# Dilated-grid attention, then 5x5 neighbourhood attention, with batch and group normalisation

A Trainium2 kernel in raw Bass, and a series of changes to it. Each change is traced through the code, then its result is given.

The first stage runs 64 units of strided pixels, peeled at both ends and two per trip of a hardware loop, with `up` selecting one of two buffers. In each unit PE projects and multiplies, ACT copies PSUM results out and takes exponentials, Pool expands keys and adds the residual, and DVE subtracts maxima and normalises. The second stage takes eight heads over 5x5 shifts. DVE, Pool and ACT write products into a ring of four tiles, PE sums score tiles into bank 0, and ACT copies each pair of score sums into `sc`. Counting semaphores such as `proj_copied`, `ring_summed` and `sc_copied` order the engines, and DMA semaphores rise by 16 per transfer.

## The inputs

The reference program's inputs, by name, type and shape:

~~~text
x: float32 [16, 64, 56, 56]
L0_conv_bn_gamma: float32 [64]
L0_conv_bn_beta: float32 [64]
L0_conv_bn_mean: float32 [64]
L0_conv_bn_var: float32 [64]
L0_conv_qk_w: float32 [128, 64]
L0_conv_v_w: float32 [64, 64]
L1_conv_w_out: float32 [64, 64]
L1_conv_b_out: float32 [64]
~~~

## The kernel

This version passes the check below. Parts that the changes do not touch are left out, as marked.

~~~python
from contextlib import ExitStack
import concourse.bass as bass
from concourse import mybir
F32 = mybir.dt.float32
ALU = mybir.AluOpType
ACT = mybir.ActivationFunctionType
AX_X = mybir.AxisListType.X
P = 128
B, C, H, W = 16, 64, 56, 56
HW = H * W
BP = B // 2
BANK = 512
WS = 7
NI = H // WS
S = WS * WS
SP = 64
ROWS = SP + S
ELT = 4 * S
UT = 2 * ELT
HEADS_R = 8
HEADS_T = HEADS_R // 2
UNITS = BP * NI
VW, VN = 48, 34
ATT_SCALE = 16 ** -0.5
BN_EPS = 1e-6
GN_EPS = 1e-5
CHUNKS = 7
STATS_UNIT = 6
STATS_OF = [range(CHUNKS + (BP - 1) * CHUNKS * q // (4 * STATS_UNIT), CHUNKS + (BP - 1) * CHUNKS * (q + 1) // (4 * STATS_UNIT))
            for q in range(4 * STATS_UNIT)]
PEEL = STATS_UNIT + 1
PAIRS_OF_TURN = [slice(0, 1), slice(1, BP), slice(0, BP)]
KS = 5
R = 2
RG = 8
GR = H // RG
HR = GR + 2 * R
WP = W + 2 * R
HALO = HR * WP
SR = GR + R
BELOW = SR * WP
PIX = GR * W
LH = 8
HD = C // LH
NK = KS * KS
CH = HD // 2
HALF_PLANE = [(dy, dx) for dy in (2, 1) for dx in range(-2, 3)] + [(0, 2), (0, 1)]
HALF_PLANE.insert(6, (0, 0))
ALL_SHIFTS = [(dy, dx) for dy in range(-2, 3) for dx in range(-2, 3)]
def slot_of(dy, dx):
    return (dy + R) * KS + dx + R
def mirrored_columns(dx):
    return max(0, dx), max(0, -dx), W - abs(dx)
S_TILES = len(HALF_PLANE)
SQUARE = HALF_PLANE.index((0, 0))
GROUPS = 4
GROUP = P // GROUPS
TILE = GROUPS * PIX
STORES = 16 * GROUPS * CH
CONSTS, ROOM = 2053, 51151
ROW = W + 2 * R
LINE = R * ROW + BP * H * ROW
ZEROS = LINE // 12
STRIP = GR * ROW
SPREADS = 16 * GROUPS * GROUPS
SUB_PARTS = KS
MAX_MAPS = [(t, slot_of(sign * dy, sign * dx)) for t, (dy, dx) in enumerate(HALF_PLANE) for sign in (1, -1)
            if sign == 1 or (dy, dx) != (0, 0)]
MAX_STEPS = len(MAX_MAPS) - 1
MAX_FROM = 20
QUADS = 5
S_RING, V_RING = 4, 4
W_BANKS = 2
RECIPROCAL_AT = 25
SCALE_AT = [1, 3]
SHARE_AT = [[8, 11, 14], [17, 19, 21, 23]]
POOL_SHARE = [[(13, 16, 18), (13, 17, 21, 22)]] * (LH - 1) + [[range(18, NK), range(15, NK)]]
LATE = (LH - 1, 1)
def pieces_of(kind):
    return GROUPS + 1 if kind == "s" else CH + 2
def t_dy(t):
    return HALF_PLANE[t][0]
def vector_order():
    order = []
    for n in range(2 * S_TILES):
        order.append(("score", 0, n // 2, n % 2))
        order += [("max", 0, m) for m in range(MAX_STEPS) if 2 * MAX_MAPS[m + 1][0] + 7 == n]
    order += [("max", 0, m) for m in range(MAX_STEPS) if 2 * MAX_MAPS[m + 1][0] + 7 >= 2 * S_TILES]
    for j in range(LH):
        order += [("sub", j, m) for m in range(SUB_PARTS)]
        own = [("value", j, half, k) for half in range(2) for k in range(NK) if k not in POOL_SHARE[j][half]]
        for n, step in enumerate(own):
            if n == len(own) - RECIPROCAL_AT:
                order.append(("reciprocal", j))
            order.append(step)
            if j < LH - 1:
                order += [("max", j + 1, m) for m in range(MAX_STEPS)
                          if n == min(len(own) - 1, MAX_FROM + m * (len(own) - MAX_FROM) // (MAX_STEPS - 2))]
    return order + [("norm",) + LATE]
def pool_order():
    order = []
    for j in range(1, LH + 1):
        own = [[("value", j - 1, half, k) for k in POOL_SHARE[j - 1][half]] for half in range(2)]
        if j == LH:
            order += [("scale", j - 2, 0), ("scale", j - 2, 1)] + own[0] + own[1] + [("scale", LH - 1, 0)]
            break
        for n, (t, a) in enumerate((t, a) for t in range(S_TILES) for a in range(2)):
            if j > 1 and n in SCALE_AT:
                order.append(("scale", j - 2, SCALE_AT.index(n)))
            order.append(("score", j, t, a))
            for half in range(2):
                if n in SHARE_AT[half]:
                    order.append(own[half][SHARE_AT[half].index(n)])
    return order
VECTOR_ORDER, TILE_ORDER = vector_order(), pool_order()
POOL_ORDER = [step for step in TILE_ORDER if step[0] != "score" or step[2] != SQUARE]
RING_ORDER = [step for step in VECTOR_ORDER if step[0] == "score"] + [step for step in TILE_ORDER if step[0] != "scale"]
SQUARE_AT = {step: n for n, step in enumerate(step for step in TILE_ORDER if step not in POOL_ORDER)}
POOL_AT = {step: n for n, step in enumerate(step for step in POOL_ORDER if step[0] != "scale")}
V_ORDER = [step for step in VECTOR_ORDER if step[0] == "value"]
RING_AT = {step: n for n, step in enumerate(RING_ORDER)}
V_AT = {step: n for n, step in enumerate(V_ORDER)}
AT_FIRST = [("s", 0, 0), ("s", 0, 1), ("s", 1, 0), ("s", 1, 1), ("v", 0, 0), ("v", 0, 1)]
LATER = [("s", j, a) for j in range(2, LH) for a in range(2)] + [("v", j, a) for j in range(1, LH) for a in range(2)]
GROUP_ORDER = [0, 2, 1, 3]
EARLY = len(GROUP_ORDER) // 2
def s_buf(j, a):
    return 2 * (j % 2) + a
def merge_orders():
    SUM_LAG = 1.0
    TOTAL = 0.8
    LOADING, FIRST_LOADS = 40.0, {("s", 0): 0.0, ("s", 1): 32.0, ("v", 0): 48.0}
    TIMES = {"max": 0.58, "sub": 2.25, "reciprocal": 2.65}
    engine_of, time_of, needs, lag_of = {}, {}, {}, {}
    todo = {"dve": list(VECTOR_ORDER), "pool": list(POOL_ORDER), "pe": [], "act": []}
    def add(eng, step, time, after, lag=0.1):
        engine_of[step], time_of[step], needs[step], lag_of[step] = eng, time, [a for a in after if a], lag
        if eng in ("pe", "act"):
            todo[eng].append(step)
    def last_of(j, half):
        return [s for s in V_ORDER + RING_ORDER if s[:3] == ("value", j, half)]
    for n, step in enumerate(RING_ORDER):
        kind, j = step[:2]
        freed = ("sum", RING_ORDER[n - S_RING]) if n >= S_RING else None
        if kind == "score":
            columns = TILE
            after = [freed, ("pixels", "s", j, step[3], pieces_of("s") - 1)]
            if n < 2 * S_TILES:
                add("dve", step, 0.15 + 1.04e-3 * columns, after)
            elif step[2] == SQUARE:
                add("act", step, 1.55, after, 0.3)
            else:
                add("pool", step, 0.15 + (1.7 if t_dy(step[2]) == 0 else 2.2 if HALF_PLANE[step[2]][1] == 0 else 1.82) * 1e-3 * columns, after)
        else:
            add("pool", step, 3.0, [freed, ("pixels", "v", j, step[2], CH + 1), ("exp", j, step[3] // KS)])
    for n, step in enumerate(V_ORDER):
        add("dve", step, 1.76, [("sum", V_ORDER[n - V_RING]) if n >= V_RING else None, ("weight", n),
                               ("pixels", "v", step[1], step[2], CH + 1)])
        add("act", ("weight", n), 0.48, [("exp", step[1], step[3] // KS), V_ORDER[n - W_BANKS] if n >= W_BANKS else None])
    for j in range(LH):
# ... lines 161 to 178 left out
        add("pe", ("fold", j), 1.0, [("parts", j), ("sub", j, SUB_PARTS - 1)])
        for k in range(4 * QUADS, NK):
            add("pe", ("total", j, k), TOTAL, [("exp", j, k // KS), ("total", j, k - 1) if k > 4 * QUADS else ("fold", j)])
        cleared = [("total", j - 2, NK - 1)] if j >= 2 else []
        if j >= 2:
            cleared += [("weight", n) for n, v in enumerate(V_ORDER) if v[1] == j - 2][-1:]
            cleared += [s for s in RING_ORDER if s[:2] == ("value", j - 2)][-1:]
        add("act", ("borders", j), 1.0, cleared)
        for t in range(S_TILES):
            before = ("copy", j, t - 1) if t else ("copy", j - 1, S_TILES - 1) if j else None
            for a in range(2):
                n = RING_AT[("score", j, t, a)]
                add("pe", ("sum", ("score", j, t, a)), 0.85 + (0.1 + 0.095 * t_dy(t) if t_dy(t) else 0),
                    [("score", j, t, a), before, ("sum", RING_ORDER[n - 1]) if n else None], SUM_LAG if j else 0.1)
            add("act", ("copy", j, t), (1 if HALF_PLANE[t] == (0, 0) else 2) * 0.5,
                [("sum", ("score", j, t, 1)), ("borders", j)], 0.4 if j else 0.1)
    for j in range(LH):
        for half in range(2):
            before = ("evict", j, 0) if half else ("parts", j)
# ... lines 198 to 243 left out
ORDERS = merge_orders()
def build(nc, x, bn_gamma, bn_beta, bn_mean, bn_var, qk_w, v_w, w_out, b_out, out):
    x1_dram = nc.dram_tensor("x1_dram", (2 * C, BP, HW), F32).ap()
    x1_flat = nc.dram_tensor("x1_wide_dram", (1, 2 * C * LINE + R * ROW), F32).ap()
    x1_lines = x1_flat[0:1, 0:2 * C * LINE].rearrange("o (p n) -> p (o n)", p=2 * C)
    x1_wide = x1_lines[:, R * ROW:].rearrange("p (bp h w) -> p bp h w", bp=BP, h=H)
    attn_dram = nc.dram_tensor("attn_dram", (2, C, BP, RG, PIX), F32).ap()
# ... lines 251 to 253 left out
    with ExitStack() as ctx:
        def sem(name):
            return ctx.enter_context(nc.semaphore(name))
        consts = ctx.enter_context(nc.sbuf_tensor("consts", [P, CONSTS], F32))
        arena = ctx.enter_context(nc.sbuf_tensor("arena", [P, ROOM], F32))
        PS = ctx.enter_context(nc.psum_tensor("PS", [P, 8, BANK], F32))
# ... lines 260 to 396 left out
        def unit_pixels(u):
            off = (u // NI) * HW + (u % NI) * W
            first = arena[:, off:off + 1] if isinstance(u, int) else arena[:, bass.ds(off, 1)]
            return bass.AP(first.tensor, first.offset, [list(first.ap[0]), [1, NI], [NI * W, WS], [NI, WS]])
        def of_pair(t, u):
            return t[:, u // NI:u // NI + 1] if isinstance(u, int) else t[:, bass.ds(u // NI, 1)]
        def residue(buf, e, r):
            return buf[:, e * ELT + r:e * ELT + r + 4 * (SP - 1) + 1:4]
        score_banks = 2, 3
        qk_bank = 4
        def by_tile(t):
            return t.rearrange("p (j i) -> p i j", i=2)
        def units(eng, unit, peel=1, tail=1):
            for u in range(peel):
                unit(u, u % 2, u == 0, False)
            with eng.Fori(0, (UNITS - tail - peel) // 2) as i:
                unit(peel + 2 * i, peel % 2, False, False)
                unit(peel + 1 + 2 * i, 1 - peel % 2, False, False)
            for u in range(peel + (UNITS - tail - peel) // 2 * 2, UNITS):
                unit(u, u % 2, False, u == UNITS - 1)
        def await_ring_tile(eng, step):
            n = RING_AT[step]
            if n < 2 * S_TILES:
                eng.wait_ge(dve_score, n + 1)
            elif step in SQUARE_AT:
                eng.wait_ge(square_made, SQUARE_AT[step] + 1)
            else:
                eng.wait_ge(pool_tile, POOL_AT[step] + 1)
        def await_scores_made(eng, j, a):
            await_ring_tile(eng, ("score", j, S_TILES - 1, a))
            if j:
                await_ring_tile(eng, ("score", j, SQUARE, a))
        def await_half_made(eng, j, half):
            eng.wait_ge(v_made, 1 + max(n for n, step in enumerate(V_ORDER) if step[:3] == ("value", j, half)))
            if POOL_SHARE[j][half]:
                await_ring_tile(eng, ("value", j, half, POOL_SHARE[j][half][-1]))
        def await_half_summed(eng, j, half):
            eng.wait_ge(v_summed, 1 + max(n for n, step in enumerate(V_ORDER) if step[:3] == ("value", j, half)))
            if POOL_SHARE[j][half]:
                eng.wait_ge(ring_summed, 1 + RING_AT[("value", j, half, POOL_SHARE[j][half][-1])])
        def await_room_for_half(eng, j, half):
            if j:
                eng.wait_ge(o_stored[half], STORES * j)
        def score_operands(step):
            _, j, t, a = step
            dy, dx = HALF_PLANE[t]
            X = xs_halves[s_buf(j, a)]
            tile = ring[RING_AT[step] % S_RING]
            here, there = X[:, :, 0:GR, R:R + W], X[:, :, dy:dy + GR, R + dx:R + dx + W]
            if dx == -1:
                here, there = there, here
            return tile.rearrange("p (g h w) -> p g h w", g=GROUPS, h=GR), here, there
# ... lines 449 to 451 left out
        def over_channels(weight):
            return weight.rearrange("p (h w) -> p h w", w=W).unsqueeze(1).to_broadcast([P, CH, GR, W])
        def by_channel(tile):
            return tile.rearrange("p (c h w) -> p c h w", c=CH, h=GR)
        @block.sync
        def _(sp):
            sp.dma_start(xs[:, 0, :], x_rows[:, 0, :]).then_inc(x_loaded[0], 16)
            sp.wait_ge(w_zeroed, 1)
            for b2 in range(2):
                rows = slice(b2 * C, (b2 + 1) * C)
                sp.dma_start(w_nat[b2][:, rows], qk_w).then_inc(par_loaded, 16)
                sp.dma_start(w_nat[2][rows, rows], v_w).then_inc(par_loaded, 16)
                sp.dma_start(w_nat[3][rows, rows], w_out).then_inc(par_loaded, 16)
# ... lines 465 to 471 left out
            sp.dma_start(x1_flat[0:1, 2 * C * LINE:], zeros[0:1, 0:R * ROW]).then_inc(edges_stored, 16)
            def store_x1(bp):
                sp.dma_start(x1_dram[:, bp, :], xs[:, bp, :]).then_inc(x1_stored[bp > BP // 2], 16)
            def widen_x1(u):
# ... lines 476 to 480 left out
            def load_for_scores(j, a, g, loaded):
                n = s_buf(j, a)
                for c in range(CH):
                    off = (g // 2 * C + j * HD + a * CH + c) * LINE + (R + BP // 2 * (g % 2) * H) * ROW
                    at = x1_flat[0:1, off:off + 1]
                    src = bass.AP(at.tensor, at.offset, [[STRIP, GROUP], [1, BELOW]])
                    dst = xs_halves[n][c * GROUP:(c + 1) * GROUP, g].rearrange("p h w -> p (h w)")
                    sp.dma_start(dst, src).then_inc(loaded[n], 16)
            def load_for_values(j, a):
                for b2 in range(2):
                    off = (b2 * C + j * HD + a * CH) * LINE
                    at = x1_flat[0:1, off:off + 1]
                    src = bass.AP(at.tensor, at.offset, [[STRIP, C], [LINE, CH], [1, HALO]])
                    dst = xv[b2 * C:(b2 + 1) * C, a * CH:(a + 1) * CH].rearrange("p c h w -> p c (h w)")
                    sp.dma_start(dst, src).then_inc(xv_loaded[a], 16)
# ... lines 496 to 533 left out
            for bp in range(BP // 2 + 1, BP):
                for u in range(bp * NI, (bp + 1) * NI):
                    widen_x1(u)
                if bp < BP - 1:
                    store_x1(bp)
            sp.wait_ge(x1_widened[1], 16 * NI * (BP // 2 - 1))
            for j in range(2):
                for a in range(2):
                    for g in GROUP_ORDER[EARLY:]:
                        load_for_scores(j, a, g, xs_loaded)
                if j == 0:
                    store_x1(BP - 1)
                    for a in range(2):
                        sp.wait_ge(xs_loaded[s_buf(0, a)], 16 * EARLY * CH)
            sp.wait_ge(x1_stats, UNITS)
            for a in range(2):
                load_for_values(0, a)
            sp.wait_ge(x1_stored[1], 16 * (BP // 2 - 1))
            def reload_x1(bp):
                sp.dma_start(x1_in[bp], x1_dram[:, bp, :]).then_inc(x1_reloaded[bp], 16)
            def reload_early():
                for a in range(2):
                    await_scores_made(sp, LH - 1, a)
                sp.wait_ge(total_done, LH - 1)
                sp.wait_ge(weight_placed, V_AT[V_ORDER[-1]] + 1 - sum(step[1] == LH - 1 for step in V_ORDER))
                for half in range(2):
                    await_half_made(sp, LH - 2, half)
                for bp in range(early_pairs):
                    reload_x1(bp)
# ... lines 563 to 571 left out
            for half in range(2):
                sp.wait_ge(o_stored[half], STORES * LH)
            for bp in range(BP):
                if bp >= early_pairs:
# ... lines 576 to 582 left out
        def _(pool):
# ... lines 584 to 590 left out
            nc.gpsimd.memset(slot_mask, 1.0).then_inc(masks_ready, 1)
            pool.wait_ge(masks_ready, 1)
            nc.gpsimd.affine_select(out=ident, in_=ident, compare_op=ALU.not_equal, fill=1.0, base=0,
                                    pattern=[[-1, P]], channel_multiplier=1)
# ... lines 595 to 605 left out
            nc.gpsimd.affine_select(out=slots, in_=slots, compare_op=ALU.is_ge, fill=0.0, base=0,
                                    pattern=[[-16, 4], [-64, 2]], channel_multiplier=1).then_inc(masks_ready, 1)
            pool.wait_ge(masks_ready, 2)
            for n in range(2):
                nc.gpsimd.affine_select(out=row_sel[:, n * C:(n + 1) * C], in_=row_sel[:, n * C:(n + 1) * C],
# ... lines 611 to 614 left out
            nc.gpsimd.affine_select(out=slots, in_=slots, compare_op=ALU.is_ge, fill=0.0, base=15,
                                    pattern=[[16, 4], [64, 2]], channel_multiplier=-1).then_inc(masks_ready, 1)
            pool.wait_ge(masks_ready, 3)
            nc.gpsimd.tensor_tensor(head_mask, slots[:, :, 0], slots[:, :, 1], ALU.add)
            for u in range(2):
# ... lines 620 to 628 left out
            i.then_inc(bufs_zeroed, 1)
            pool.wait_ge(bufs_zeroed, 1)
            for u in range(2):
                for e in range(2):
# ... lines 633 to 635 left out
            def expand_keys(k, up):
                b2, e = k // 2, k % 2
                for r in range(2):
                    keys = residue(qk_sb[up][b2], e, 2 + r)[:, 0:S]
                    i = nc.gpsimd.tensor_tensor(k_bd[k][:, r], keys.unsqueeze(1).to_broadcast([P, HEADS_T, S]),
                                                head_mask.unsqueeze(2).to_broadcast([P, HEADS_T, S]), ALU.mult)
                i.then_inc(kbd_ready, 1)
            def add_residual(u, up):
                pool.wait_ge(res_ready, 2 * u + 2)
                v = unit_pixels(u)
                nc.gpsimd.tensor_tensor(v, v, res[up].rearrange("p (i a c) -> p i a c", i=NI, a=WS),
                                        ALU.add).then_inc(added, 1)
            def unit(u, up, first, last):
                for k in range(4):
                    if k % 2 == 0:
                        pool.wait_ge(proj_copied, 3 * u + k + 1)
                    if not first:
                        pool.wait_ge(s_done, 4 * u + k - 3)
                    expand_keys(k, up)
                    if k == 1 and not (isinstance(u, int) and u < 2):
                        add_residual(u - 2, up)
            units(pool, unit, peel=2)
            add_residual(UNITS - 2, 0)
            add_residual(UNITS - 1, 1)
            def room_in_ring(step):
                if RING_AT[step] >= S_RING:
                    pool.wait_ge(ring_summed, RING_AT[step] + 1 - S_RING)
            def score_product(step):
                _, j, t, a = step
                if t == 0:
                    pool.wait_ge(xs_ready[s_buf(j, a)], j // 2 + 1)
                room_in_ring(step)
                tile, x_part, by = score_operands(step)
                nc.gpsimd.tensor_tensor(tile, x_part, by, ALU.mult).then_inc(pool_tile, 1)
            def value_product(step):
                _, j, half, k = step
                pool.wait_ge(xv_ready[half], j + 1)
                pool.wait_ge(lexp_done, SUB_PARTS * j + k // KS + 1)
                room_in_ring(step)
                tile = by_channel(ring[RING_AT[step] % S_RING][:, 0:CH * PIX])
# ... lines 676 to 679 left out
            def scale_half(j, half):
                pool.wait_ge(evicted, 2 * j + half + 1)
                pool.wait_ge(lden_spread, SPREADS * (j + 1))
                nc.gpsimd.tensor_tensor(o_loc[half], o_loc[half], lden_of_rows, ALU.mult).then_inc(out_scaled, 1)
            for step in POOL_ORDER:
# ... lines 685 to 691 left out
        def _(act):
# ... lines 693 to 702 left out
            def gather(u, up):
                nc.scalar.activation(tok[up].rearrange("p (i a c) -> p i a c", i=NI, a=WS), unit_pixels(u),
                                     ACT.Identity, bias=of_pair(t_bias, u), scale=of_pair(t_scale, u)
                                     ).then_inc(tok_ready, 1)
            def copy_qk(u, up, b2):
                act.wait_ge(qk_done, u + 1)
                nc.scalar.activation(qk_sb[up][b2][:, 0:UT], PS[:, qk_bank + b2, 0:UT], ACT.Copy).then_inc(proj_copied, 1)
            def copy_v(u, up):
                act.wait_ge(v_done, u + 1)
                nc.scalar.activation(v_ch[up][:, :, :, 0:S], PS[:, 0, 0:UT].rearrange("p (e s r) -> p e r s", e=2, r=4),
                                     ACT.Relu).then_inc(proj_copied, 1)
            def place_values(u, up, e):
                act.wait_ge(vtr_done, u + 1)
                groups = PS[:, 1, e * 2 * P:(e + 1) * 2 * P].rearrange("p (g n) -> p g n", n=16)
                for h in range(2):
                    rows = slice(h * SP, h * SP + S)
                    i = nc.scalar.activation(v_bd[up][e][rows, :, h * 16:h * 16 + 16], groups[rows], ACT.Copy)
                i.then_inc(vbd_ready, 1)
            def exponentials(n, k):
                act.wait_ge(sub_done, n + 1)
                nc.scalar.activation(probs[k][:, :, 0:S], probs[k][:, :, 0:S], ACT.Exp,
                                     scale=ATT_SCALE).then_inc(exp_done, 1)
            def copy_transposed(n, k, ready=True):
                act.wait_ge(pt_done, n + 1)
                if not (isinstance(n, int) and n < 2):
                    act.wait_ge(pv_done, n - 1)
                nc.scalar.activation(probs_T[k % 2][:, :, 0:ROWS], PS[:, 7, :].rearrange("p (j n) -> p j n", j=4)[:, :, 0:ROWS],
                                     ACT.Copy).then_inc(pt_copied, 1)
            gather(0, 0)
            copy_qk(0, 0, 0)
            copy_v(0, 0)
            copy_qk(0, 0, 1)
            gather(1, 1)
            def unit(u, up, first, last):
                for k in range(4):
                    n = 4 * u + k
                    if k == 2 and not last:
                        copy_qk(u + 1, 1 - up, 0)
                    if not (first and k == 0):
                        copy_transposed(n - 1, (k - 1) % 4)
                    exponentials(n, k)
                    if k < 2:
                        place_values(u, up, k)
                    elif k == 2 and not last:
                        copy_v(u + 1, 1 - up)
                    elif not last:
                        copy_qk(u + 1, 1 - up, 1)
                    if k == 3 and not (isinstance(u, int) and (u == STATS_UNIT or u + 2 >= UNITS)):
                        gather(u + 2, up)
                if isinstance(u, int) and u == STATS_UNIT:
                    group_roots(1)
                    nc.scalar.preload_act_table(ACT.Exp)
                    act.wait_ge(affine_ready, 2)
                    gather(u + 2, up)
            units(act, unit, peel=PEEL, tail=3)
            copy_transposed(4 * UNITS - 1, 3)
            group_roots(2)
            nc.scalar.preload_act_table(ACT.Exp)
            act.wait_ge(row_par_ready, 1)
            def normalise_pixels(kind, j, a, piece):
                X = xs_halves[s_buf(j, a)] if kind == "s" else xv[:, a * CH:(a + 1) * CH]
                if piece < GROUPS:
                    if kind == "s":
                        n = GROUP_ORDER[piece]
                        if piece == 0 and j < 2:
                            act.wait_ge(xs_early[s_buf(j, a)], 16 * CH * EARLY)
                        elif piece == (EARLY if j < 2 else 0):
                            act.wait_ge(xs_loaded[s_buf(j, a)], 16 * CH * (EARLY + GROUPS * (j // 2)))
                        scale, bias = (par_s[:, m, 2 * j + a, n:n + 1] for m in range(2))
                    else:
# ... lines 773 to 788 left out
                if end == 1:
                    i.then_inc(xs_ready[s_buf(j, a)] if kind == "s" else xv_ready[a], 1)
            PIXEL_ORDER = [step[1:4] for step in ORDERS["act"] if step[0] == "pixels" and step[4] == GROUPS - 1]
            def clear_borders(j):
                if j >= 2:
                    act.wait_ge(total_done, j - 1)
                    for half in range(2):
                        if POOL_SHARE[j - 2][half]:
                            await_ring_tile(act, ("value", j - 2, half, POOL_SHARE[j - 2][half][-1]))
                for dx in (-2, -1, 1, 2):
                    slots = sorted(slot_of(-dy, -dx) for dy, x in HALF_PLANE if x == dx)
# ... lines 800 to 804 left out
            def copy_scores(j, t):
                dy, dx = HALF_PLANE[t]
                act.wait_ge(ring_summed, RING_AT[("score", j, t, 1)] + 1)
                src = PS[:, 0, 0:(GR + dy) * W].rearrange("p (h w) -> p h w", w=W)
                dst = sc[j % 2][:, slot_of(dy, dx), :].rearrange("p (h w) -> p h w", w=W)
                i = nc.scalar.activation(dst, src[:, dy:dy + GR], ACT.Copy)
                if (dy, dx) != (0, 0):
                    to, at, width = mirrored_columns(dx)
                    dst = sc[j % 2][:, slot_of(-dy, -dx), :].rearrange("p (h w) -> p h w", w=W)
                    i = nc.scalar.activation(dst[:, :, to:to + width], src[:, 0:GR, at:at + width], ACT.Copy)
                i.then_inc(sc_copied, 1)
            def square(step):
                _, j, t, a = step
                act.wait_ge(xs_ready[s_buf(j, a)], j // 2 + 1)
                act.wait_ge(ring_summed, RING_AT[step] + 1 - S_RING)
                tile, pixels, _ = score_operands(step)
                nc.scalar.activation(tile, pixels, ACT.Square).then_inc(square_made, 1)
            def seed_max(j):
                act.wait_ge(sc_copied, j * S_TILES + MAX_MAPS[0][0] + 1)
                if j:
                    act.wait_ge(lden_done, j)
                nc.scalar.activation(smax, sc[j % 2][:, MAX_MAPS[0][1], :], ACT.Copy).then_inc(lmax_seeded, 1)
            def exponentials_of_part(j, m):
                act.wait_ge(lsub_done, SUB_PARTS * j + m + 1)
                v = sc[j % 2][:, m * KS:(m + 1) * KS, :].rearrange("p k n -> p (k n)")
                nc.scalar.activation(v, v, ACT.Exp).then_inc(lexp_done, 1)
            def place_weight(n):
                _, j, _, k = V_ORDER[n]
# ... lines 833 to 866 left out
        def _(dve):
            steps = [0]
            def step(i):
                steps[0] += 1
                i.then_inc(st, 1)
                dve.wait_ge(st, steps[0])
            def group_stats(stage, turn, chunks):
                b0, b1 = PAIRS_OF_TURN[turn].start, PAIRS_OF_TURN[turn].stop
                mean, var = mean_var[:, b0:b1, 0], mean_var[:, b0:b1, 1]
                g_m, g_d, g_s, tmp = (t[:, b0:b1] for t in (g_mean, g_dev, g_std, t_tmp))
                paired = PS[:, 1, b0:b1]
                if stage == 0:
                    for bp in range(b0, b1):
                        i = nc.vector.bn_aggr(mean_var[:, bp, :], chunk_stats[:, bp * chunks * 6:(bp + 1) * chunks * 6])
                    step(i)
                    nc.vector.tensor_copy(tmp, mean).then_inc(gn_in, 1)
                elif stage == 1:
                    dve.wait_ge(gn_out, 2 * turn + 1)
                    step(nc.vector.tensor_copy(g_m, paired))
                    step(nc.vector.tensor_tensor(g_d, mean, g_m, ALU.subtract))
                    step(nc.vector.tensor_tensor(g_s, g_d, g_d, ALU.mult))
                    nc.vector.tensor_tensor(tmp, g_s, var, ALU.add).then_inc(gn_in, 1)
                elif stage == 2:
                    dve.wait_ge(gn_out, 2 * turn + 2)
                    nc.vector.tensor_scalar(g_s, paired, GN_EPS, None, ALU.add).then_inc(sq_in, 1)
                else:
                    dve.wait_ge(sq_out, turn + 2)
                    step(nc.vector.reciprocal(g_rstd[:, b0:b1], g_d))
                    return nc.vector.scalar_tensor_tensor(out=g_bias[:, b0:b1], in0=g_m, scalar=-1.0,
                                                          in1=g_rstd[:, b0:b1], op0=ALU.mult, op1=ALU.mult)
            def stats(chunks):
                for n in chunks:
                    if n % CHUNKS == 0:
                        dve.wait_ge(x_loaded[n // CHUNKS], 16)
                    w = HW // CHUNKS
                    i = nc.vector.bn_stats(chunk_stats[:, 6 * n:6 * n + 6],
                                           xs[:, n // CHUNKS, n % CHUNKS * w:(n % CHUNKS + 1) * w])
                return i
            def affine(i, pairs):
                step(i)
                nc.vector.tensor_scalar(t_scale[:, pairs], g_rstd[:, pairs], bn_inv, None, ALU.mult)
                nc.vector.tensor_scalar(t_bias[:, pairs], g_bias[:, pairs], bn_inv, bn_off, ALU.mult,
                                        ALU.add).then_inc(affine_ready, 1)
            step(stats(range(CHUNKS)))
            dve.wait_ge(par_loaded, 16 * 16)
            dve.wait_ge(masks_ready, 3)
            nc.vector.tensor_scalar(bn_off, par[:, 3:4], BN_EPS, None, ALU.add).then_inc(wT_ready, 1)
            dve.wait_ge(w_transposed, 1)
            nc.vector.tensor_copy(w_T_all, PS[:, 1, :]).then_inc(wT_ready, 1)
# ... lines 916 to 927 left out
            def subtract_max(n, k):
# ... lines 929 to 935 left out
                nc.vector.tensor_tensor(probs[k].rearrange("p (j i) s -> p i j s", i=2)[:, :, :, 0:S], bank,
                                        by_tile(row_max[k % 2]).unsqueeze(3).to_broadcast([P, 2, HEADS_T, S]),
                                        ALU.subtract).then_inc(sub_done, 1)
            def normalise(n, k, up):
                b2, e = k // 2, k % 2
                rd = rden[k % 2].rearrange("p (j q) -> p j q", q=2)
                o = PS[:, 6, 0:4 * VW].rearrange("p (j n) -> p j n", j=4)
                dve.wait_ge(pv_done, n + 1)
                nc.vector.reciprocal(rd, o[:, :, 32:34]).then_inc(rden_done, 1)
                dve.wait_ge(rden_done, n + 1)
                dst = o_tok[up][:, e, :, b2, :].rearrange("p q (j d) -> p j q d", j=4)
                i = nc.vector.tensor_tensor(dst, o[:, :, 0:32].rearrange("p j (q d) -> p j q d", q=2),
                                            rd.unsqueeze(3).to_broadcast([P, 4, 2, 16]), ALU.mult)
                i.then_inc(norm_done, 1)
            def order_tokens(u, up):
                dve.wait_ge(ot_done, u + 1)
                if not (isinstance(u, int) and u < 2):
                    dve.wait_ge(added, u - 1)
                for e in range(2):
                    src = PS[:, 1, e * 2 * P:(e + 1) * 2 * P].rearrange("p (h r s) -> p h r s", h=2, r=2)[:, :, :, 0:S]
                    dst = res[up][:, e * ELT:(e + 1) * ELT].rearrange("p (s r h) -> p h r s", r=2, h=2)
                    nc.vector.tensor_copy(dst, src).then_inc(res_ready, 1)
            def unit(u, up, first, last):
                for k in range(4):
                    n = 4 * u + k
                    if not (first and k < 3):
                        normalise(n - 3, (k - 3) % 4, up if k >= 3 else 1 - up)
                    subtract_max(n, k)
                    if isinstance(u, int) and u == STATS_UNIT and k >= 1:
                        i = group_stats(k - 1, 1, CHUNKS)
                        if k == 3:
                            affine(group_stats(3, 1, CHUNKS), PAIRS_OF_TURN[1])
                    if k == 3 and not first:
                        order_tokens(u - 1, 1 - up)
                    if k == 0 and not (isinstance(u, int) and u < 4):
                        unit_stats(u - 4)
                    if isinstance(u, int) and u < STATS_UNIT:
                        step(stats(STATS_OF[n]))
            def unit_stats(u):
                s = chunk_stats[:, 6 * u:6 * u + 6] if isinstance(u, int) else chunk_stats[:, bass.ds(6 * u, 6)]
                nc.vector.bn_stats(s, unit_pixels(u)).then_inc(x1_stats, 1)
            units(dve, unit, peel=PEEL)
            for k in range(1, 4):
                normalise(4 * UNITS - 4 + k, k, 1)
            order_tokens(UNITS - 1, 1)
            for u in range(UNITS - 4, UNITS):
                dve.wait_ge(added, u + 1)
                unit_stats(u)
            dve.wait_ge(x1_stats, UNITS)
            for stage in range(4):
                i = group_stats(stage, 2, NI)
            i.then_inc(pair_ready, 1)
            dve.wait_ge(sel_done, 1)
# ... lines 989 to 1001 left out
            def score_product(task):
                _, j, t, a = task
                if t == 0:
                    dve.wait_ge(xs_ready[s_buf(0, a)], 1)
                if RING_AT[task] >= S_RING:
                    dve.wait_ge(ring_summed, RING_AT[task] + 1 - S_RING)
                tile, x_part, by = score_operands(task)
                nc.vector.tensor_tensor(tile, x_part, by, ALU.mult).then_inc(dve_score, 1)
            def max_step(j, m):
                unit, slot = MAX_MAPS[m + 1]
                dve.wait_ge(sc_copied, j * S_TILES + unit + 1)
                if m:
                    dve.wait_ge(lmax_done, MAX_STEPS * j + m)
                else:
                    dve.wait_ge(lmax_seeded, j + 1)
                nc.vector.tensor_tensor(smax, sc[j % 2][:, slot, :], smax, ALU.max).then_inc(lmax_done, 1)
            def subtract_part(j, m):
                if m == 0:
                    dve.wait_ge(lmax_done, MAX_STEPS * (j + 1))
                v = sc[j % 2][:, m * KS:(m + 1) * KS, :]
# ... lines 1022 to 1065 left out
        def _(pe):
# ... lines 1067 to 1077 left out
            def await_project(u):
                pe.wait_ge(tok_ready, u + 1)
                if not (isinstance(u, int) and u == 0):
                    pe.wait_ge(proj_copied, 3 * u)
            def project_qk(up, h):
                cols = slice(h * ELT, (h + 1) * ELT)
# ... lines 1084 to 1088 left out
                                             start=True, stop=True)
                if h == 1:
                    i.then_inc(qk_done, 1)
            def project_v(up, h):
                cols = slice(h * ELT, (h + 1) * ELT)
                i = nc.tensor.matmul(PS[:, 0, cols], wv_T, tok[up][:, cols], start=True, stop=True)
                if h == 1:
                    i.then_inc(v_done, 1)
            def transpose_v(u, up):
                pe.wait_ge(proj_copied, 3 * u + 2)
                if not (isinstance(u, int) and u < 2):
                    pe.wait_ge(res_ready, 2 * u - 2)
                for e in range(2):
                    for r in range(2):
                        i = nc.tensor.transpose(PS[:, 1, (2 * e + r) * P:(2 * e + r + 1) * P],
                                                v_ch[up][:, e, 2 * r:2 * r + 2, :].rearrange("p r s -> p (r s)"), ident)
                i.then_inc(vtr_done, 1)
            def scores(n, k, up):
                b2, e = k // 2, k % 2
# ... lines 1108 to 1138 left out
            def await_output(u):
                pe.wait_ge(norm_done, 4 * u + 4)
                pe.wait_ge(vbd_ready, 2 * UNITS if isinstance(u, int) and u == UNITS - 1 else 2 * u + 4)
            def transpose_output(up):
                for e in range(2):
# ... lines 1144 to 1149 left out
            for h in range(2):
                project_qk(0, h)
                project_v(0, h)
            def unit(u, up, first, last):
                for k in range(4):
                    n = 4 * u + k
                    m = (k - 2) % 4
                    scores(n, k, up)
                    if k in (1, 2) and not last:
                        project_qk(1 - up, k - 1)
                    if not (first and k == 0):
                        transpose_probs(n - 1, (k - 1) % 4)
                    if k < 2 and not last:
                        if k == 0:
                            await_project(u + 1)
                        project_v(1 - up, k)
                    if k == 0:
                        transpose_v(u, up)
                    if isinstance(u, int) and u == STATS_UNIT and k >= 2:
                        pe.wait_ge(vbd_ready, 2 * u + 2)
                        pair_means(1, k - 2)
                        if k == 3:
                            pe.wait_ge(sq_in, 2)
                    if k == 3 and not first:
                        await_output(u - 1)
                        transpose_output(1 - up)
                    if not (first and k < 2):
                        await_values(n - 2, 2 * u + m % 2 + 1 - (0 if k >= 2 else 2))
                        weigh_values(n - 2, m, up if k >= 2 else 1 - up, range(3))
                    if not (last and k == 3):
                        pe.wait_ge(kbd_ready, n + 2)
                        pe.wait_ge(sub_done, n + 1)
                    if not (first and k < 2):
                        weigh_values(n - 2, m, up if k >= 2 else 1 - up, range(3, 4)).then_inc(pv_done, 1)
            units(pe, unit, peel=PEEL)
            transpose_probs(4 * UNITS - 1, 3)
            for k in (2, 3):
                await_values(4 * UNITS - 4 + k, 2 * UNITS)
                weigh_values(4 * UNITS - 4 + k, k, 1).then_inc(pv_done, 1)
            await_output(UNITS - 1)
            transpose_output(1)
            for k in range(2):
                pair_means(2, k)
            pe.wait_ge(pair_ready, 1)
            nc.tensor.transpose(PS[0:2 * BP, 1, 0:P], g_pair, ident).then_inc(sel_done, 1)
            pe.wait_ge(pair_ready, 2)
            for n in range(2):
                for b2 in range(2):
                    i = nc.tensor.matmul(PS[b2 * C:(b2 + 1) * C, 2, n * C:(n + 1) * C], row_sel[0:2 * BP, n * C:(n + 1) * C],
                                         pair_T[0:2 * BP, b2 * C:(b2 + 1) * C], start=True, stop=True)
            i.then_inc(sel_done, 1)
            def sum_scores(task):
                _, j, t, a = task
                if a == 0 and (j or t):
                    pe.wait_ge(sc_copied, j * S_TILES + t)
                await_ring_tile(pe, task)
                above = HALF_PLANE[t][0] * W
                tile = ring[RING_AT[task] % S_RING]
                for g in range(GROUPS):
                    mm = nc.tensor.matmul(PS[g * GROUP:(g + 1) * GROUP, 0, above:above + PIX], fold,
                                          tile[:, g * PIX:(g + 1) * PIX], start=a == 0, stop=a == 1 and not above)
                if above:
                    for g in range(GROUPS):
                        mm = nc.tensor.matmul(PS[g * GROUP:(g + 1) * GROUP, 0, 0:above], fold_below,
                                              tile[:, (g + 1) * PIX - above:(g + 1) * PIX], start=False, stop=a == 1)
                mm.then_inc(ring_summed, 1)
# ... lines 1216 to 1280 left out
_INS = ["x", "L0_conv_bn_gamma", "L0_conv_bn_beta", "L0_conv_bn_mean", "L0_conv_bn_var", "L0_conv_qk_w",
        "L0_conv_v_w", "L1_conv_w_out", "L1_conv_b_out"]
def kernel(**inputs):
# ... lines 1284 to 1289 left out
    for name in _INS:
        a = _np.ascontiguousarray(inputs[name])
        arrays[f"in_{name}_dram"] = a
        args.append(nc.dram_tensor(f"in_{name}_dram", a.shape, _mybir.dt.from_np(a.dtype), kind="ExternalInput").ap())
    args.append(nc.dram_tensor("out_dram", (B, C, H, W), _mybir.dt.float32, kind="ExternalOutput").ap())
# ... lines 1295 to 1298 left out
~~~

## The check

Each version is built for the chip and then run in the instruction-level simulator with its race detector on. The run must end, and the outputs must be finite and agree with the reference within bounds. A version can fail by a data race (a PSUM bank conflict among them), a semaphore race, a deadlock, NaN or inf, wrong values, a read of memory that it has not written, or a refusal by the build. The simulator fills memory that was never written with NaN and refuses most reads of bytes that still belong to an earlier tile.

## Change 1, to the kernel above

~~~diff
--- before.py
+++ after.py
@@ -648,7 +648,7 @@
             def unit(u, up, first, last):
                 for k in range(4):
                     if k % 2 == 0:
-                        pool.wait_ge(proj_copied, 3 * u + k + 1)
+                        pool.wait_ge(proj_copied, 3 * u + k // 2 + 2)
                     if not first:
                         pool.wait_ge(s_done, 4 * u + k - 3)
                     expand_keys(k, up)
@@ -729,24 +729,22 @@
                 nc.scalar.activation(probs_T[k % 2][:, :, 0:ROWS], PS[:, 7, :].rearrange("p (j n) -> p j n", j=4)[:, :, 0:ROWS],
                                      ACT.Copy).then_inc(pt_copied, 1)
             gather(0, 0)
-            copy_qk(0, 0, 0)
             copy_v(0, 0)
-            copy_qk(0, 0, 1)
+            for b2 in range(2):
+                copy_qk(0, 0, b2)
             gather(1, 1)
             def unit(u, up, first, last):
                 for k in range(4):
                     n = 4 * u + k
-                    if k == 2 and not last:
-                        copy_qk(u + 1, 1 - up, 0)
                     if not (first and k == 0):
                         copy_transposed(n - 1, (k - 1) % 4)
                     exponentials(n, k)
                     if k < 2:
                         place_values(u, up, k)
-                    elif k == 2 and not last:
-                        copy_v(u + 1, 1 - up)
                     elif not last:
-                        copy_qk(u + 1, 1 - up, 1)
+                        if k == 2:
+                            copy_v(u + 1, 1 - up)
+                        copy_qk(u + 1, 1 - up, k - 2)
                     if k == 3 and not (isinstance(u, int) and (u == STATS_UNIT or u + 2 >= UNITS)):
                         gather(u + 2, up)
                 if isinstance(u, int) and u == STATS_UNIT:
@@ -967,7 +965,7 @@
                             affine(group_stats(3, 1, CHUNKS), PAIRS_OF_TURN[1])
                     if k == 3 and not first:
                         order_tokens(u - 1, 1 - up)
-                    if k == 0 and not (isinstance(u, int) and u < 4):
+                    if k == 1 and not (isinstance(u, int) and u < 4):
                         unit_stats(u - 4)
                     if isinstance(u, int) and u < STATS_UNIT:
                         step(stats(STATS_OF[n]))
@@ -1095,7 +1093,7 @@
                 if h == 1:
                     i.then_inc(v_done, 1)
             def transpose_v(u, up):
-                pe.wait_ge(proj_copied, 3 * u + 2)
+                pe.wait_ge(proj_copied, 3 * u + 3)
                 if not (isinstance(u, int) and u < 2):
                     pe.wait_ge(res_ready, 2 * u - 2)
                 for e in range(2):
~~~

The ACT engine now copies a unit's values before both query-key halves, the Pool and PE waits on `proj_copied` are renumbered, and `unit_stats` moves from `k == 0` to `k == 1`. Two things are to be checked: whether each `proj_copied` count covers the copy its waiter reads and can be reached, and whether `unit_stats(u - 4)` reads finished pixels and leaves intact the `chunk_stats` columns `group_stats` reads.

Each `copy_v` and `copy_qk`, all on ACT, increments `proj_copied` once. For unit u the counts are now 3u + 1 for the values and 3u + 2 and 3u + 3 for the two halves. Pool's `3 * u + k // 2 + 2` is 3u + 2 at k = 0 and 3u + 3 at k = 2, matching the half `k // 2` that `expand_keys` reads. ACT reaches 3u + 2 at k = 2 of unit u - 1, behind `exponentials` 4u - 2, which uses only keys of unit u - 1. `transpose_v` asks for all three copies. ACT issues them ahead of `place_values(u, up, 0)`, which needs that transpose. `await_project(u + 1)`, just earlier on PE, already waits for 3u + 3, and for u = 63 the total is 3 + 63 × 3 = 192.

`order_tokens(u - 2)`, called at k = 3 of unit u - 1, waits for `added` at u - 3, so unit u - 4 is finished before k = 0 and before k = 1. At unit 6, `group_stats(0, 1, CHUNKS)` reads pairs 1 to 7, columns 42 to 335. Through unit 6, `unit_stats` has covered units 0 to 2, columns 0 to 17. The last turn reads only after `x1_stats` reaches 64.

Verdict: it passes the check.

Result: the version passed the check.

## Change 2, on top of change 1

~~~diff
--- before.py
+++ after.py
@@ -1093,7 +1093,7 @@
                 if h == 1:
                     i.then_inc(v_done, 1)
             def transpose_v(u, up):
-                pe.wait_ge(proj_copied, 3 * u + 3)
+                pe.wait_ge(proj_copied, 3 * u + 1)
                 if not (isinstance(u, int) and u < 2):
                     pe.wait_ge(res_ready, 2 * u - 2)
                 for e in range(2):
~~~

The wait on `proj_copied` in `transpose_v` goes from `3 * u + 3` to `3 * u + 1`. Two things are to be checked: whether count `3 * u + 1` implies that `copy_v` has filled `v_ch[up]` for unit `u`, and whether PE's later reads of `qk_sb` and writes to the projection banks are ordered after the two `copy_qk` calls by other waits.

On ACT, `copy_v` is the first of a unit's three copies, in the prologue for unit 0 and at k = 2 of unit u - 1 otherwise. Units before u give 3u increments. The Trainium skill's page on PSUM says that ScalarE's queue is strict FIFO and that an increment attached to an engine instruction fires on its completion. Increment 3u + 1 is therefore `copy_v` of unit u, and `v_ch[up]` is full. For u = 63 that is 190 of 192; for every earlier u the wait is met on arrival, since `await_project(u + 1)`, which asks for 3u + 3, stands before it on PE.

`scores(n, k, up)` for n = 4u stands ahead of `transpose_v` and never rested on its wait. Each later call follows `pe.wait_ge(kbd_ready, n + 2)`. `kbd_ready` rises once per `expand_keys`, and Pool has waited for 3u + 2 before k = 0 and for 3u + 3 before k = 2. Half 0 is thus ordered before scores 4u + 1, and half 1 before scores 4u + 2. The projections of unit u + 1 all follow `await_project(u + 1)`, which waits for 3u + 3, before their banks are overwritten.

Verdict: it passes the check.

Result: the version passed the check.

## Change 3, to the kernel above

~~~diff
--- before.py
+++ after.py
@@ -975,8 +975,8 @@
                 s = chunk_stats[:, 6 * u:6 * u + 6] if isinstance(u, int) else chunk_stats[:, bass.ds(6 * u, 6)]
                 nc.vector.bn_stats(s, unit_pixels(u)).then_inc(x1_stats, 1)
             units(dve, unit, peel=PEEL)
-            for k in range(1, 4):
-                normalise(4 * UNITS - 4 + k, k, 1)
+            normalise(4 * UNITS - 2, 2, 1)
+            normalise(4 * UNITS - 1, 3, 1)
             order_tokens(UNITS - 1, 1)
             for u in range(UNITS - 4, UNITS):
                 dve.wait_ge(added, u + 1)
@@ -1095,7 +1095,7 @@
                 if h == 1:
                     i.then_inc(v_done, 1)
             def transpose_v(u, up):
-                pe.wait_ge(proj_copied, 3 * u + 2)
+                pe.wait_ge(proj_copied, 3 * u + 3)
                 if not (isinstance(u, int) and u < 2):
                     pe.wait_ge(res_ready, 2 * u - 2)
                 for e in range(2):
~~~

The vector engine's closing loop over `normalise` becomes two calls, for `k` 2 and 3, and `transpose_v` waits for `proj_copied` at `3 * u + 3` instead of `3 * u + 2`. Two things are to be checked: whether ACT can reach `3 * u + 3` without needing that `transpose_v`, and whether the `normalise` calls cover every `n`, so that `rden_done` and `norm_done` reach their awaited counts.

ACT copies a unit in the order `copy_qk` half 0, `copy_v`, `copy_qk` half 1, so 3u + 3 counts all three. The last is issued at k = 3 of unit u - 1, or in the prologue, ahead of `place_values(u, up, 0)`, which needs `vtr_done`. `await_project(u + 1)` on PE already asks for 3u + 3, and for u = 63 the total is 3 + 63 × 3 = 192. This wait can be met.

In `unit`, DVE calls `normalise(n - 3, ...)` for n from 3 to 255, which covers 0 to 252, 253 calls. The two closing calls are 254 and 255, so 253 has none. Each call adds one to `rden_done` and `norm_done`. `normalise(254)` first waits for `pv_done` at 255. `await_values` on PE, not printed, may hold that back; even with it granted, the reciprocal brings `rden_done` to 254, and `dve.wait_ge(rden_done, n + 1)` asks for 255, whose increment stands behind this wait on DVE. `norm_done` stays at 253, while PE's `await_output(UNITS - 1)` needs 256. `order_tokens(UNITS - 1, 1)` is never reached, `res_ready` stays at 126, and Pool's last `add_residual` waits for 128.

Verdict: it deadlocks.

Result: the version deadlocked.

~~~text
DeadlockException: Deadlock detected!
simulate(): machine quiescent with 44 timeline(s) still parked — deadlock:
  core 0 I-1258: parked on SemWait { wait: SyncWait { sync_type: semaphore, id: 138, ant_name: Some("res_ready"), wait_mode: sem_ge_imm, wait_value: Some(128), wait_reg: None }, receive_overhead_ns: 35 }
  core 0 I-1260: parked on DeviceAcquire { device: Engine { engine: Pool, component: WAIT_STAGE }, role: OTHER, parts: DeviceParts { mask: 65535, mode: 0 } }
  core 0 I-2423: parked on SemWait { wait: SyncWait { sync_type: semaphore, id: 117, ant_name: Some("sq_in"), wait_mode: sem_ge_imm, wait_value: Some(3), wait_reg: None }, receive_overhead_ns: 8 }
  core 0 I-2424: parked on DeviceAcquire { device: Engine { engine: Activation, component: WAIT_STAGE }, role: OTHER, parts: DeviceParts { mask: 65535, mode: 0 } }
[cut]
~~~
